# A change to a kernel

A Trainium2 kernel in raw Bass. Each change is traced through the code before it is run; then its result is given, and at the end why.

## The inputs

The reference program's inputs, by name, type and shape:

~~~text
x: float32 [16, 112, 256]
ctx_1024: float32 [16, 375, 256]
mask_Bx1xS2_ik1: int32 [16, 1, 375]
L0_xattn_Wq: float32 [256, 256]
L0_xattn_bq: float32 [256]
L0_xattn_Wk: float32 [256, 256]
L0_xattn_bk: float32 [256]
L0_xattn_Wv: float32 [256, 256]
L0_xattn_bv: float32 [256]
L0_xattn_Wo: float32 [256, 256]
L0_xattn_bo: float32 [256]
L0_xattn_g0: float32 [256]
L0_xattn_beta0: float32 [256]
L0_ffn_gate_w: float32 [256, 8]
L0_ffn_gate_b: float32 [8]
L0_ffn_rw1: float32 [8, 256, 512]
L0_ffn_rb1: float32 [8, 512]
L0_ffn_rw2: float32 [8, 256, 512]
L0_ffn_rb2: float32 [8, 512]
L0_ffn_rw3: float32 [8, 512, 256]
L0_ffn_rb3: float32 [8, 256]
L0_ffn_sw1: float32 [2, 256, 512]
L0_ffn_sb1: float32 [2, 512]
L0_ffn_sw2: float32 [2, 256, 512]
L0_ffn_sb2: float32 [2, 512]
L0_ffn_sw3: float32 [2, 512, 256]
L0_ffn_sb3: float32 [2, 256]
L1_xattn_Wq: float32 [256, 256]
L1_xattn_Wk: float32 [256, 256]
L1_xattn_Wv: float32 [256, 256]
L1_xattn_Wo: float32 [256, 256]
L1_ffn_W: float32 [256, 256]
L1_ffn_b: float32 [256]
L1_ffn_V_r: float32 [256, 32]
L1_ffn_C: float32 [256, 32]
~~~

## The kernel

This version passes the check below. Parts that the changes do not touch are left out, as marked.

~~~python
from contextlib import ExitStack
import concourse.bass as bass
from concourse import mybir
F32 = mybir.dt.float32
BF16 = mybir.dt.bfloat16
I32 = mybir.dt.int32
ALU = mybir.AluOpType
AX_X = mybir.AxisListType.X
ACT = mybir.ActivationFunctionType
P = 128
B, S, D = 16, 112, 256
K = 375
KC = 125
NKC = K // KC
KP = (NKC - 1) * KC + P
C = D // P
G = 4
NG = B // G
GS = G * S
E, SE, H = 8, 2, 512
HM = H // P
NH, HD = 16, 16
NT_E = B * S // P
NTILE = 2 * B * S // P + E
REGION = B * S + P
ROWS = E * REGION + E * P
IDLE = E * REGION - (NTILE - E) * P
NV = 10
# ... lines 29 to 38 left out
def wait_alone(eng, always, semaphore, value):
    value = eng.to_reg(value)
    eng.wait_ge(always, 1)
    eng.wait_ge(semaphore, value)
def first_layer(nc, ctx, stages, then, dram, x_res, xh_moe, weight1, weight2, slots, expert_row, row_base, weights, mhalf, ps, bank, ident, ones, tiles_ready, scattered, new_semaphore, pool_semaphore, block):
    def sb(name, shape, dt=F32):
        return ctx.enter_context(nc.sbuf_tensor(name, shape, dt))
# ... lines 46 to 48 left out
    (ctxT, ctxn, mask_i, drop, keep, sc, scm, probs, pT, uT, qT, xhT, xh), (wk1, wv1, cT, ka, kr, va), (sw1, sw2, sw3, gluT) = stages
# ... lines 50 to 77 left out
    x1T = sb("x1T", [P, C, GS])
    lg_row = sb("lg_row", [E, GS])
    silu = sb("silu", [P, 2, GS])
    iota = sb("iota", [S, E])
    before = sb("before", [S, S])
    lower = sb("lower", [S, E, E])
    steps = sb("steps", [S, NT_E])
    tiles = sb("tiles", [S, NTILE])
# ... lines 86 to 108 left out
    first = sb("first", [S, E])
    started = sb("started", [S, E - 1, NTILE])
    unused = sb("unused", [S, E - 1])
    expert_f = sb("expert_f", [S, NTILE])
    base_f = sb("base_f", [S, NTILE])
    total = sb("total", [S, 1])
    used = sb("used", [S, NTILE])
    pad_f = sb("pad_f", [P, E])
    pads = sb("pads", [P, E], I32)
    s = {n: sem(n) for n in (
# ... lines 119 to 123 left out
        "lr_ps", "lr_ready", "l_ps", "l_read", "p12_ps", "silu_ready", "glu_ready", "sh_ps", "sh_read", "sb3_added",
        "k_ps", "k1_ready", "k_read", "k2_ready", "k3_ready", "v_ps", "v_ready", "va_ready",
# ... lines 126 to 134 left out
    experts, second = then(s)
    @block.sync
    def _(sp):
        for dst, name in ((wq_t, "wq_t"), (wk_t, "wk_t")):
            sp.dma_start(dst, dram[name].rearrange("(c p) n -> p c n", p=P)).then_inc(s["qk_in"], 16)
        def load_inputs(i):
            sp.dma_start(x_res[:, i * G:(i + 1) * G, :], dram["x"][i * G:(i + 1) * G].rearrange("b s d -> s b d")).then_inc(s[f"x_in{i}"], 16)
        def load_context(i, j):
            b = i * G + j
            sp.dma_start(ctxT[:, j, :, :], dram["ctx_t"][b].rearrange("(c p) k -> p c k", p=P)).then_inc(s[f"ctx_in{j}"], 16)
            sp.dma_start(ctxn[:, j, :, :], dram["ctx"][b].rearrange("(c p) d -> p c d", p=KC)).then_inc(s[f"ctx_in{j}"], 16)
        def load_keyed(b):
            sp.dma_start(cT[:, b % 3, :, :], dram["ctx_t"][b].rearrange("(c p) k -> p c k", p=P)).then_inc(s[f"cT_in{b % 3}"], 16)
        def keyed(b):
            sp.wait_ge(s["k3_ready"], b + 1)
            sp.dma_start(dram["kscr"][b].rearrange("s p x -> p s x"), ka[:, b % 2, :, :, :].rearrange("p s c k -> p s (c k)")).then_inc(s[f"k_out{b % 2}"], 16)
            if b < NV:
                sp.wait_ge(s["v_ready"], b + 1)
                sp.dma_start(dram["vscr"][b], va[:, b % 2, :, :, :].rearrange("p c h d -> p (c h d)")).then_inc(s[f"v_out{b % 2}"], 16)
            if b + 3 < B:
                sp.wait_ge(s["k_ps"], b + 1)
                if b < NV:
                    sp.wait_ge(s["v_ps"], b + 1)
                load_keyed(b + 3)
        load_inputs(0)
        load_context(0, 0)
        load_context(0, 1)
# ... lines 162 to 164 left out
        load_context(0, 2)
        load_keyed(1)
        load_context(0, 3)
        load_keyed(2)
        load_inputs(1)
        for dst, name in ((g0_b, "g0"), (beta_b, "beta0")):
            sp.dma_start(dst[:], dram[name].rearrange("(o n) -> o n", o=1).to_broadcast([S, D])).then_inc(s["small_in"], 16)
# ... lines 172 to 174 left out
        sp.dma_start(sb3_b[:], dram["sb3"].rearrange("(o e) n -> o e n", o=1).to_broadcast([S, SE, D])).then_inc(s["small_in"], 16)
        for j in range(G):
            sp.wait_ge(s["u_ps"], j + 1)
            load_context(1, j)
            keyed(j)
            if j < 3:
                dst, name = ((sw1, "sw1"), (sw2, "sw2"), (sw3, "sw3"))[j]
                sp.dma_start(dst[:], dram[name].rearrange("e (c p) n -> p e c n", p=P)).then_inc(s["shared_in"], 16)
        for dst, name in ((before, "before"), (iota, "iota"), (lower, "lower"), (steps, "steps"), (tiles, "tiles"), (region, "region"), (partition, "partition")):
            sp.dma_start(dst[:], dram[name]).then_inc(s["route_in"], 16)
        sp.wait_ge(s["zeros_ready"], 1)
        sp.dma_start(dram["xg"][E * REGION:ROWS, :].rearrange("(t p) d -> p t d", p=P),
                     zeros[:].unsqueeze(1).to_broadcast([P, E, D])).then_inc(s["idle_rows"], 16)
        load_inputs(2)
        load_inputs(3)
        for i in range(1, NG - 1):
            for j in range(G):
                sp.wait_ge(s["u_ps"], i * G + (j + 1))
                load_context(i + 1, j)
# ... lines 194 to 199 left out
        def load_weights(dst, name, sign):
            for e in range(E):
                sp.dma_start(dst[:, e, :, :], dram[name][e].rearrange("(c p) n -> p c n", p=P)).then_inc(s[sign], 16)
        load_weights(rw1, "rw1", "rw_in")
        keyed(12)
        load_weights(rw2, "rw2", "rw_in")
        for b in range(13, B):
            keyed(b)
        for q in range(2):
            sp.wait_ge(s[f"k_out{q}"], 16 * (B // 2))
# ... lines 210 to 216 stand in the diff
        n = Count()
        def load_mask(b):
            pool.dma_start(mask_i[:, b % 2, :], dram["mask"][b].to_broadcast([S, K])).then_inc(s[f"mask_in{b % 2}"], 16)
        def mask(b):
            j = b % G
            pool.wait_ge(s[f"mask_in{b % 2}"], (b // 2 + 1) * 16)
            if b >= G:
                pool.wait_ge(s["max_ready"], b - G + 1)
            pool.tensor_scalar(drop[:, j, :], mask_i[:, b % 2, :], 0.0, None, ALU.is_equal).then_inc(s["pool"], 1)
            pool.wait_ge(s["pool"], n())
            if b + 2 < B:
                load_mask(b + 2)
            pool.tensor_scalar(keep[:, j, :], drop[:, j, :], -1.0, 1.0, ALU.mult, ALU.add).then_inc(s["kept"], 1)
            pool.wait_ge(s["kept"], b + 1)
            pool.tensor_scalar(add[:, j, :], drop[:, j, :], NEG, None, ALU.mult).then_inc(s["keep_ready"], 1)
        def power(what, i):
            pool.wait_ge(s["mv_ready"], NORMS[what, i] + 1)
            pool.tensor_scalar(rstd[:], mv[:, :, 1], EPS, None, ALU.add).then_inc(s["pool"], 1)
            pool.wait_ge(s["pool"], n())
            pool.tensor_tensor(rstd[:], rstd[:], mhalf[:], ALU.pow).then_inc(s["rstd_ready"], 1)
        def add_bias(i):
            pool.wait_ge(s["sb3_ready"], 2)
            pool.wait_ge(s["xh1_ready"], (i + 1) * G)
            pool.tensor_tensor(x_res[:, i * G:(i + 1) * G, :], x_res[:, i * G:(i + 1) * G, :],
                               sb3_b[:, 0, :].unsqueeze(1).to_broadcast([S, G, D]), ALU.add).then_inc(s["sb3_added"], 1)
# ... lines 242 to 246 left out
        power("x", 0)
        for b in range(G):
            mask(b)
        pool.memset(va[:], 1.0).then_inc(s["va_ready"], 1)
# ... lines 251 to 253 left out
        pool.wait_ge(s["sb3_ready"], 1)
        pool.tensor_scalar(sb3_b[:, 0, :], sb3_b[:, 0, :], 1.0 / SE, None, ALU.mult).then_inc(s["sb3_ready"], 1)
        def scatter(i):
            pool.wait_ge(s["slots_ready"], i + 1)
            for b in range(i * G, (i + 1) * G):
                for k in range(2):
                    pool.indirect_dma_start(out=dram["xg"], out_offset=bass.IndirectOffsetOnAxis(ap=places[0:S, k, b:b + 1], axis=0),
# ... lines 261 to 269 stand in the diff
            power("h", i)
            add_bias(i)
            if 1 <= i < NG - 1:
                scatter(i - 1)
        scatter(NG - 1)
        pool.wait_ge(s["zeros_ready"], 1)
        pool.wait_ge(s["pads_ready"], 1)
        for e in range(E):
            pool.indirect_dma_start(out=dram["xg"], out_offset=bass.IndirectOffsetOnAxis(ap=pads[:, e:e + 1], axis=0),
                                    in_=zeros[:], in_offset=None).then_inc(scattered, 16)
        experts["gpsimd"](pool, second["ones"])
        second["gpsimd"](pool, n)
    @block.vector
    def _(v):
# ... lines 284 to 295 left out
        def normalized(what, i, dst, sign):
            v.wait_ge(s["mv_ready"], NORMS[what, i] + 1)
            v.wait_ge(s["rstd_ready"], NORMS[what, i] + 1)
            for j in range(G):
                V.tensor_scalar(dst(j), x_res[:, i * G + j, :], mv[:, j, 0:1], rstd[:, j:j + 1],
# ... lines 301 to 347 left out
        def scaled(i, at):
            v.wait_ge(s["rstd_ready"], NORMS["a", i] + 1)
            for j in range(G):
                v.wait_ge(done, at - (G - 1 - j))
                V.scalar_tensor_tensor(o_sb[:, j, :], o_sb[:, j, :], rstd[:, j:j + 1], beta_b[:], ALU.mult, ALU.add).then_inc(done, 1)
                n()
        def added(i, at):
            for j in range(G):
                v.wait_ge(done, at - (G - 1 - j))
# ... lines 357 to 363 left out
        def glu(i, m):
# ... lines 365 to 367 left out
            V.scalar_tensor_tensor(gluT[:, m, :], bank[up_in(i, m)[1]][:, 0:GS], sb12[:, 1, m:m + 1], silu[:, m % 2, :],
                                   ALU.add, ALU.mult).then_inc(s["glu_ready"], 1)
        def shared_out(i, j):
# ... lines 371 to 373 left out
            V.scalar_tensor_tensor(x_res[:, b, :], bank[j % 2][0:S, 0:D], 1.0 / SE, x_res[:, b, :], ALU.mult, ALU.add).then_inc(s["sh_read"], 1)
# ... lines 375 to 383 left out
        def wide(ap):
            return ap.unsqueeze(2).to_broadcast([S, G, E])
        def over_tokens(ap):
            return ap.unsqueeze(1).to_broadcast([S, G, E])
# ... lines 388 to 425 left out
        def slotted(i):
# ... lines 427 to 438 left out
            for k, one in enumerate((one1, one2)):
# ... lines 440 to 444 left out
        def tiles_of_experts():
# ... lines 446 to 450 left out
            V.tensor_tensor(over[:], count[:].unsqueeze(2).to_broadcast([S, E, NT_E]),
                            steps[:].unsqueeze(1).to_broadcast([S, E, NT_E]), ALU.is_gt).then_inc(done, 1)
# ... lines 453 to 455 left out
            V.tensor_tensor(prod[:], lower[:], ntile[:].unsqueeze(1).to_broadcast([S, E, E]), ALU.mult).then_inc(done, 1)
            v.wait_ge(done, n())
            V.tensor_reduce(first[:], prod[:], axis=AX_X, op=ALU.add).then_inc(done, 1)
            v.wait_ge(done, n())
            V.tensor_tensor(started[:], tiles[:].unsqueeze(1).to_broadcast([S, E - 1, NTILE]),
                            first[:, 1:E].unsqueeze(2).to_broadcast([S, E - 1, NTILE]), ALU.is_ge).then_inc(done, 1)
# ... lines 462 to 464 left out
            V.tensor_copy(expert_row[:], expert_f[0:1, :]).then_inc(tiles_ready, 1)
            V.tensor_scalar(unused[:], ntile[:, 0:E - 1], -float(P), float(REGION), ALU.mult, ALU.add).then_inc(done, 1)
            v.wait_ge(done, n())
            V.tensor_tensor(started[:], started[:], unused[:].unsqueeze(2).to_broadcast([S, E - 1, NTILE]), ALU.mult).then_inc(done, 1)
# ... lines 469 to 471 left out
            V.tensor_tensor(total[:], first[:, E - 1:E], ntile[:, E - 1:E], ALU.add).then_inc(done, 1)
# ... lines 473 to 481 left out
            V.tensor_copy(row_base[:], base_f[0:1, :]).then_inc(tiles_ready, 1)
        def slots_of_outputs():
            V.scalar_tensor_tensor(shift[:], first[:], float(P), region[0:S, :], ALU.mult, ALU.subtract).then_inc(done, 1)
            v.wait_ge(done, n())
            for k, one in enumerate((one1, one2)):
                V.tensor_tensor(moved[:], one[:], shift[:].unsqueeze(1).to_broadcast([S, B, E]), ALU.mult).then_inc(done, 1)
# ... lines 488 to 531 left out
        at = n.now()
        scaled(0, at)
        at = n.now()
        added(0, at)
        hidden_stats(0)
        hidden_normalized(0)
        for i in range(1, NG):
# ... lines 539 to 572 left out
            at = n.now()
            glu(i - 1, 6)
            scaled(i, at)
            at = n.now()
# ... lines 577 to 579 left out
            added(i, at)
# ... lines 581 to 611 left out
        experts["vector"](v)
        second["vector"](v, n)
    @block.scalar
    def _(a):
        A = nc.scalar.activation
        for dst, name in ((wv_t, "wv_t"), (wo, "wo0")):
            a.dma_start(dst, dram[name].rearrange("(c p) n -> p c n", p=P)).then_inc(s["fold_in"], 16)
# ... lines 619 to 621 left out
        def turned_over(what, i, dst):
            for c in range(C):
                a.wait_ge(s["T_ps"], TURNS[what, i] * C + (c + 1))
                A(dst[:, c, :], bank[6 + c][:, 0:GS], ACT.Copy).then_inc(s["T_ready"], 1)
        def queries(i):
            for m in range(C):
                a.wait_ge(s["q_ps"], i * C + (m + 1))
                A(qT[:, m, :], bank[4 + m][:, 0:GS], ACT.Identity, bias=bqk[:, m:m + 1]).then_inc(s["q_ready"], 1)
        def gates_in_rows(i):
            a.wait_ge(s["lr_ps"], i + 1)
            A(lg_row[:], bank[6][0:E, 0:GS], ACT.Identity, bias=gb[:, 0:1]).then_inc(s["lr_ready"], 1)
        def exps(b):
            j = b % G
            a.wait_ge(s["max_ready"], b + 1)
            A(probs[:, b % 2, :], scm[:, b % 2, :], ACT.Exp, bias=nmx[:, j:j + 1], accum_out=rsum[:, j:j + 1]).then_inc(s["p_ready"], 1)
        def p_out(b):
# ... lines 638 to 640 left out
            A(pT[:, b % 2, :], bank[6][0:KC, 0:NKC * S], ACT.Copy).then_inc(s["pT_ready"], 1)
        def silus(i, m):
# ... lines 643 to 645 left out
            A(silu[:, m % 2, :], bank[up_in(i, m)[0]][:, 0:GS], ACT.Silu, bias=sb12[:, 0, m:m + 1]).then_inc(s["silu_ready"], 1)
        def keys(b):
            a.wait_ge(s["k_ps"], b + 1)
            if b >= 2:
                a.wait_ge(s[f"k_out{b % 2}"], b // 2 * 16)
            A(ka[:, b % 2, 0, :, :], ps[:, 2:4, 0:KP], ACT.Copy).then_inc(s["k1_ready"], 1)
        def values(b):
            a.wait_ge(s["v_ps"], b + 1)
            if b >= 2:
                a.wait_ge(s[f"v_out{b % 2}"], b // 2 * 16)
            A(va[:, b % 2, 0:2, :, 0:HD], bank[2][0:KC, :].rearrange("p (c h d) -> p c h d", c=2, d=HD), ACT.Copy)
            A(va[:, b % 2, 2, :, 0:HD], bank[3][0:KC, 0:D].rearrange("p (h d) -> p h d", d=HD), ACT.Copy).then_inc(s["v_ready"], 1)
# ... lines 658 to 664 left out
        a.wait_ge(s["va_ready"], 1)
# ... lines 666 to 678 left out
        def gates_up(i):
            a.wait_ge(s["sub_ready"], i + 1)
            A(gates[:], gates[:], ACT.Exp).then_inc(s["exp_ready"], 1)
        for i in range(1, NG):
# ... lines 683 to 704 left out
            if b < NV:
                values(b)
            if i + 1 < NG:
                for b in range(i * G + 1, (i + 1) * G):
                    keys(b)
                    if b < NV:
                        values(b)
        turned_over("h", NG - 1, x1T)
        gates_in_rows(NG - 1)
        gates_up(NG - 1)
        keys(13)
        keys(14)
        silus(NG - 1, 0)
# ... lines 718 to 724 stand in the diff
        mm = nc.tensor.matmul
        def turn_over(what, i, src):
            for c in range(C):
                for j in range(G):
                    last = nc.tensor.transpose(bank[6 + c][:, j * S:(j + 1) * S], src(j)[:, c * P:(c + 1) * P], ident[0:S, 0:S])
                last.then_inc(s["T_ps"], 1)
        def inputs_in(i):
# ... lines 732 to 740 left out
            for m in range(C):
                for c in range(C):
                    last = mm(bank[4 + m][:, 0:GS], wqk[:, c, m * P:(m + 1) * P], xhT[:, c, :], start=c == 0, stop=c == C - 1)
# ... lines 744 to 749 left out
        def scores(b):
            i, j = divmod(b, G)
# ... lines 752 to 757 left out
        def gated(i):
# ... lines 759 to 763 left out
            for c in range(C):
                last = mm(bank[6][0:E, 0:GS], gw[:, c, :], x1T[:, c, :], start=c == 0, stop=c == C - 1)
# ... lines 766 to 770 left out
        def p_T(b):
            t.wait_ge(s["p_ready"], b + 1)
            t.wait_ge(s["pT_ready"], b)
            for k in range(NKC):
                last = nc.tensor.transpose(bank[6][0:KC, k * S:(k + 1) * S], probs[:, b % 2, k * KC:(k + 1) * KC], ident[0:S, 0:S])
            last.then_inc(s["pT_ps"], 1)
        def u(b):
# ... lines 778 to 780 left out
            for m in range(C):
                for k in range(NKC):
                    last = mm(bank[7][:, m * S:(m + 1) * S], ctxn[:, j, k, m * P:(m + 1) * P], pT[:, b % 2, k * S:(k + 1) * S],
                              start=k == 0, stop=k == NKC - 1)
# ... lines 785 to 790 left out
        def up(i, m):
            if m == 0:
                t.wait_ge(s["shared_in"], 48)
                t.wait_ge(s["sh_read"], i * G)
            elif i < NG - 1:
                t.wait_ge(s["glu_ready"], i * U + m)
            elif m > 1:
                t.wait_ge(s["glu_ready"], i * U + (m - 1))
            e, h = divmod(m, HM)
            for k, w in enumerate((sw1, sw2)):
                for c in range(C):
                    last = mm(bank[up_in(i, m)[k]][:, 0:GS], w[:, e, c, h * P:(h + 1) * P], x1T[:, c, :], start=c == 0, stop=c == C - 1)
            last.then_inc(s["p12_ps"], 1)
        def down(i, j):
# ... lines 805 to 807 left out
            else:
                t.wait_ge(s["sh_read"], b - 1)
            for m in range(U):
                e, h = divmod(m, HM)
                last = mm(bank[j % 2][0:S, 0:D], gluT[:, m, j * S:(j + 1) * S], sw3[:, e, h, :], start=m == 0, stop=m == U - 1)
            last.then_inc(s["sh_ps"], 1)
        def keys(b):
            t.wait_ge(s[f"cT_in{b % 3}"], (b // 3 + 1) * 16)
            t.wait_ge(s["k_read"], b)
            t.wait_ge(s["v_ready"], min(b, NV))
# ... lines 818 to 821 left out
        def values(b):
            t.wait_ge(s["k_read"], b + 1)
            for k in range(NKC):
                for c in range(C):
                    last = mm(bank[2 + k // 2][0:KC, (k % 2) * D:(k % 2 + 1) * D], cT[:, b % 3, c, k * KC:(k + 1) * KC],
                              wv1[:, c, :], start=c == 0, stop=c == C - 1)
            last.then_inc(s["v_ps"], 1)
# ... lines 829 to 882 left out
        for i in range(1, NG):
# ... lines 884 to 914 left out
            if b < NV:
                values(b)
            down(i - 1, 0)
            if i + 1 < NG:
# ... lines 919 to 924 left out
                if b + 2 < NV:
                    values(b + 2)
                keys(b + 3)
                if b + 3 < NV:
# ... lines 929 to 946 left out
        t.wait_ge(s["sh_read"], B)
        t.wait_ge(s["k_read"], B)
        t.wait_ge(s["v_ready"], NV)
        t.wait_ge(s["slots_ready"], NG)
        t.wait_ge(s["rw_in"], 3 * 16 * E)
        experts["tensor"](t)
        second["tensor"](t)
def routed_experts(nc, tensors, dram, expert_row, row_base, weights, ps, bank, ident, always, tiles_ready, scattered, new_semaphore, pool_semaphore):
    def sem(name):
        return new_semaphore(name)
    rw1, rw2, rw3 = weights
    h1, h2, act1, glu, rows, rowsT, rb12, rb3, y, gT = tensors
    s = {n: sem("c_" + n) for n in (
        "rows_in0", "rows_in1", "rT_ps", "rT_ready", "p1_ps", "p2_ps", "h1_ready", "silu_ready", "h2_ready",
        "glu_ready", "gT_ps", "gT_ready", "y_ps", "y_ready", "bias_in0", "bias_in1")}
# ... lines 962 to 984 stand in the diff
        def load_bias(n, q):
            e = pool.value_load(expert_row[0:1, bass.ds(n, 1)], min_val=0, max_val=E - 1)
            pool.dma_start(rb3[:, q, :], dram["rb3"][bass.ds(e, 1), :].to_broadcast([P, D])).then_inc(s[f"rb3_in{q}"], 16)
        def store(n, q):
            wait_alone(pool, always, s["y_ready"], n + 1)
            pool.dma_start(yscr[bass.ds(n * P, P), :], y[:, q, :]).then_inc(s[f"y_out{q}"], 16)
        for q in range(2):
            load_bias(q, q)
        with pool.Fori(0, NTILE // 2 - 1) as i:
# ... lines 994 to 999 left out
        for q in range(2):
            pool.wait_ge(s[f"y_out{q}"], 16 * (NTILE // 2))
    def vector(v):
# ... lines 1003 to 1021 left out
        front(2, 0, 1)
        back(1, 1, None)
        with v.Fori(1, NTILE // 2 - 1) as i:
            front(i * 2 + 1, 1, i)
            back(i * 2, 0, i)
            front(i * 2 + 2, 0, i + 1)
            back(i * 2 + 1, 1, i)
# ... lines 1029 to 1035 stand in the diff
            A(rowsT[:, q, :], bank[0][:, 0:C * P], ACT.Copy).then_inc(s["rT_ready"], 1)
        def gT_out(n, q):
            a.wait_ge(s["gT_ps"], n + 1)
            A(gT[:, q, :], bank[5], ACT.Copy).then_inc(s["gT_ready"], 1)
        def silu(n, q):
            a.wait_ge(s["h1_ready"], n + 1)
            A(act1[:, q, :], h1[:, q, :], ACT.Silu).then_inc(s["silu_ready"], 1)
# ... lines 1043 to 1053 stand in the diff
    def tensor(t):
        mm = nc.tensor.matmul
        def rows_T(n, q, turn):
            t.wait_ge(s[f"rows_in{q}"], (turn + 1) * 16)
            if not (isinstance(n, int) and n == 0):
                t.wait_ge(s["rT_ready"], n)
            for c in range(C):
                last = nc.tensor.transpose(bank[0][:, c * P:(c + 1) * P], rows[:, q, c * P:(c + 1) * P], ident[:])
            last.then_inc(s["rT_ps"], 1)
        def up(n, q):
            e = t.value_load(expert_row[0:1, bass.ds(n, 1)], min_val=0, max_val=E - 1)
            t.wait_ge(s["rT_ready"], n + 1)
            for k, (w, sign) in enumerate(((rw1, "p1_ps"), (rw2, "p2_ps"))):
# ... lines 1067 to 1074 left out
        def down(n, q):
            e = t.value_load(expert_row[0:1, bass.ds(n, 1)], min_val=0, max_val=E - 1)
# ... lines 1077 to 1093 left out
        with t.Fori(1, NTILE // 2 - 1) as i:
# ... lines 1095 to 1102 left out
def second_layer(nc, tensors, first, routed, dram, out, x_res, weight1, weight2, slots, mhalf, ps, bank, ident, new_semaphore, pool_semaphore):
    DEPTH = 3 * 2 * HD
    QUAD = 4
    yscr, kscr, vscr, qscr = (dram[n] for n in ("yscr", "kscr", "vscr", "qscr"))
    ((wv1, cT, qst, vt, va, yg, xh, xhT, qa, qr, pT, outT, heads, res, mxh, mr, mparts, mT, rec),
     (wq1, wo1, wf, vrT, cfT, bf_b, identb, stat, mv, rstd, kst)) = tensors
    s = {n: new_semaphore("d_" + n) for n in (
        "weights_in", "wf_ps", "wf_ready", "identb_ready", "below_in", "scaled", "added", "mixed", "xh_ready",
        "q_ps", "q1_ready", "q_read", "q2_ready", "q3_ready", "q_out", "qs_in0", "qs_in1",
# ... lines 1112 to 1115 left out
    s.update({n: first[n] for n in ("mv_ready", "rstd_ready", "T_ps", "T_ready", "dve", "pool", "cT_in0", "cT_in1", "cT_in2", "wv1_in",
                                    "va_ready", "v_ps", "v_ready", "v_out0", "v_out1", "k_out0", "k_out1")})
# ... lines 1118 to 1123 left out
    def blocks_in(b):
        i, j = divmod(b, G)
# ... lines 1126 to 1137 left out
        return bank[6 + j % 2][:, D:D + C * S].rearrange("p (c t) -> p c t", c=C)
    def queries_counted(i):
        return G + i * C
    def queries_in(b):
        i, j = divmod(b, G)
        if i == 0:
            return s[f"qs_in{j % 2}"], (j // 2 + 1) * 6 * 16
# ... lines 1145 to 1170 stand in the diff
            sp.dma_start(cT[:, m % 3, :, :], dram["ctx_t"][b].rearrange("(c p) k -> p c k", p=P)).then_inc(s[f"cT_in{m % 3}"], 16)
        def load_values(b):
            sp.dma_start(vt[:, b % 2, :, :, :].rearrange("p c h d -> p (c h d)"), vscr[b]).then_inc(s[f"v_in{b % 2}"], 16)
        def no_rows(slot):
# ... lines 1175 to 1190 stand in the diff
            sp.wait_ge(s["below_in"], 2 * 16)
            for k in range(3):
                sp.dma_start(qst[DEPTH + k:DEPTH + k + 1, i % 2, :, j * S:(j + 1) * S], mT[k * NH:(k + 1) * NH, b % 2, :]).then_inc(s[f"mrow_in{b % 2}"], 16)
        def results(i):
            for j in range(G):
                sp.wait_ge(s["res_ready"], i * G + (j + 1))
# ... lines 1197 to 1218 stand in the diff
            if b + 1 < B:
                maxima(b + 1)
            if j == 3 and i:
                results(i - 1)
        results(NG - 1)
        for j in range(G):
            sp.wait_ge(s[f"res_out{j}"], 16 * NG)
    def add_bias(pool, i):
        pool.wait_ge(s["xh_ready"], (NORMS["f", i] + 1) * G)
        pool.wait_ge(s["weights_in"], 16 * 6)
        nc.gpsimd.tensor_tensor(x_res[:, i * G:(i + 1) * G, :], x_res[:, i * G:(i + 1) * G, :],
# ... lines 1230 to 1236 stand in the diff
            if i:
                pool.wait_ge(s[f"y_in{j}"], i * 32)
            for k in range(2):
                pool.indirect_dma_start(out=yg[:, b % (2 * G), k, :], out_offset=None, in_=yscr,
                                        in_offset=bass.IndirectOffsetOnAxis(ap=slots[0:S, k, b:b + 1], axis=0)).then_inc(s[f"y_in{j}"], 16)
        def rstd_of_batch(j):
            pool.wait_ge(s["mv_ready"], FIRST_NORM + j + 1)
# ... lines 1244 to 1251 left out
        def combine(i):
            for j in range(G):
                b = i * G + j
                for k in range(2):
# ... lines 1256 to 1259 left out
                    nc.gpsimd.tensor_tensor(x_res[:, b, :], x_res[:, b, :], yg[:, b % (2 * G), k, :], ALU.add).then_inc(s["added"], 1)
        def split_queries(i):
# ... lines 1262 to 1264 left out
            nc.gpsimd.tensor_copy(qa[:, 1, :, :], qr[:]).then_inc(s["q2_ready"], 1)
            pool.wait_ge(s["q2_ready"], G + i)
            nc.gpsimd.tensor_tensor(qa[:, 2, :, :], qr[:], qa[:, 1, :, :], ALU.subtract).then_inc(s["q3_ready"], 1)
# ... lines 1268 to 1294 left out
    def vector(v, n):
        V, done = nc.vector, s["dve"]
        def combined(j):
            v.wait_ge(s[f"y_in{j}"], 32)
            V.scalar_tensor_tensor(x_res[:, j, :], yg[:, j, 0, :], weight1[:, j:j + 1], x_res[:, j, :], ALU.mult, ALU.add).then_inc(s["mixed"], 1)
            v.wait_ge(s["mixed"], 2 * j + 1)
            V.scalar_tensor_tensor(x_res[:, j, :], yg[:, j, 1, :], weight2[:, j:j + 1], x_res[:, j, :], ALU.mult, ALU.add).then_inc(s["mixed"], 1)
# ... lines 1302 to 1308 left out
        def rest_of_first(j):
            at = slice(j * S, (j + 1) * S)
            v.wait_ge(s["q1_ready"], j + 1)
            V.scalar_tensor_tensor(qr[:, :, at], first_q(j), 0.25, qa[:, 0, :, at], ALU.mult, ALU.subtract).then_inc(s["q_read"], 1)
            v.wait_ge(s["q_read"], j + 1)
            V.tensor_copy(qa[:, 1, :, at], qr[:, :, at]).then_inc(s["q2_ready"], 1)
            v.wait_ge(s["q2_ready"], j + 1)
            V.tensor_tensor(qa[:, 2, :, at], qr[:, :, at], qa[:, 1, :, at], ALU.subtract).then_inc(s["q3_ready"], 1)
# ... lines 1317 to 1332 left out
        def rest_of_queries(i):
            for m in range(C):
                v.wait_ge(s["q1_ready"], queries_counted(i - 1) + (m + 1))
                if m == 0:
                    v.wait_ge(s["q3_ready"], G + i - 1)
                V.scalar_tensor_tensor(qr[:, m, :], bank[2 + m][:, 0:GS], 0.25, qa[:, 0, m, :], ALU.mult, ALU.subtract).then_inc(s["q_read"], 1)
# ... lines 1339 to 1353 left out
        def turned(b):
# ... lines 1355 to 1357 left out
            V.tensor_copy(mT[:, b % 2, :], ps[0:3 * NH, 0, 0:S // 2].bitcast(BF16)).then_inc(s["mT_ready"], 1)
        def finish(b):
            v.wait_ge(s["out_ps"], b + 1)
            out_ps = bank[2][0:S, :].rearrange("p (h d) -> p h d", d=32)
            V.reciprocal(rec[:].unsqueeze(2), out_ps[:, :, HD:HD + 1]).then_inc(s["heads_ready"], 1)
            v.wait_ge(s["heads_ready"], b * 2 + 1)
            V.tensor_tensor(heads[:, b, :].rearrange("p (h d) -> p h d", d=HD), out_ps[:, :, 0:HD],
                            rec[:].unsqueeze(2).to_broadcast([S, NH, HD]), ALU.mult).then_inc(s["heads_ready"], 1)
# ... lines 1366 to 1377 left out
        v.wait_ge(s["weights_in"], 16 * 6)
# ... lines 1379 to 1408 left out
        for b in range(B):
# ... lines 1410 to 1421 left out
            elif what == "q" and i > 1:
# ... lines 1423 to 1435 left out
            elif what == "o":
                attended(i)
            elif what == "f":
# ... lines 1439 to 1446 left out
        normalized(NG - 1, NORMS["f", NG - 1])
        results(NG - 1)
    def scalar(a):
        A = nc.scalar.activation
        def late_values(b):
            lo, hi = late_banks(b)
# ... lines 1453 to 1461 stand in the diff
            A(xhT[:, :, at], first_T(j), ACT.Copy).then_inc(s["T_ready"], 1)
            a.wait_ge(s["q_ps"], j + 1)
            A(qa[:, 0, :, at], first_q(j), ACT.Copy, scale=0.25).then_inc(s["q1_ready"], 1)
        def turned_over(what, i):
            for c in range(C):
                a.wait_ge(s["T_ps"], TN + TURNS[what, i] * C + (c + 1))
                A(xhT[:, c, :], bank[c][:, 0:GS], ACT.Copy).then_inc(s["T_ready"], 1)
        def queries(i):
            for m in range(C):
                a.wait_ge(s["q_ps"], queries_counted(i - 1) + (m + 1))
                if m == 0 and i == 1:
                    for q in range(2):
                        a.wait_ge(s[f"qs_in{q}"], G // 2 * 6 * 16)
                elif m == 0:
                    a.wait_ge(s["q_out"], (i - 1) * 16)
                A(qa[:, 0, m, :], bank[2 + m][:, 0:GS], ACT.Copy, scale=0.25).then_inc(s["q1_ready"], 1)
        def scaled(i, js):
            for j in js:
                b = i * G + j
                a.wait_ge(s[f"y_in{j}"], (i + 1) * 32)
                for k, w in enumerate((weight1, weight2)):
                    A(yg[:, b % (2 * G), k, :], yg[:, b % (2 * G), k, :], ACT.Copy, scale=w[:, b:b + 1]).then_inc(s["scaled"], 1)
        def exps(b, q):
            for k in range(NKC):
                a.wait_ge(s["st_ps"], (b * 4 + q) * NKC + (k + 1))
                A(pT[:, q % 2, k, :], bank[4 + k][0:KC, 0:QUAD * S], ACT.Exp).then_inc(s["p_ready"], 1)
        def keep_outputs(b):
            a.wait_ge(s["pv_ps"], b + 1)
            A(outT[:].rearrange("p q t -> p (q t)"), bank[7][:, 0:GS], ACT.Copy).then_inc(s["outT_ready"], 1)
        def store_queries(i):
            a.wait_ge(s["q3_ready"], G + i)
            a.dma_start(qscr[i].rearrange("s p x -> p s x"), qa[:].rearrange("p s c t -> p s (c t)")).then_inc(s["q_out"], 16)
        def load_queries(i):
            a.wait_ge(s["q_out"], i * 16)
            for r, k in enumerate((0, 0, 0, 1, 1, 2)):
                a.dma_start(qst[r * HD:(r + 1) * HD, i % 2, :, :].rearrange("p h t -> p (h t)"),
                            qscr[i, k].rearrange("(d g) x -> d (g x)", d=HD)).then_inc(s[f"qs_in{i % 2}"], 16)
        def load_values(b):
            a.wait_ge(s[f"v_out{b % 2}"], (b // 2 + 1) * 16)
            a.dma_start(vt[:, b % 2, :, :, :].rearrange("p c h d -> p (c h d)"), vscr[b]).then_inc(s[f"v_in{b % 2}"], 16)
        late_values(NV)
# ... lines 1503 to 1508 stand in the diff
        first_of_batch(2)
# ... lines 1510 to 1517 stand in the diff
            if b:
                keep_outputs(b - 1)
                if b + 1 < B:
                    load_values(b + 1)
            if b % G == 1 and b // G + 1 < NG:
                store_queries(b // G + 1)
# ... lines 1524 to 1530 left out
            if b + 4 < B:
                load_keys(a, b + 4)
# ... lines 1533 to 1542 left out
    def tensor(t):
        mm = nc.tensor.matmul
        def late_values(b):
            m = late_load(b)
            lo, hi = late_banks(b)
            t.wait_ge(s[f"cT_in{m % 3}"], (m // 3 + 1) * 16)
            if b == NV:
                t.wait_ge(s["wv1_in"], 2 * 16)
            t.wait_ge(s["v_ready"], b - 1)
            for k in range(NKC):
                for c in range(C):
                    last = mm(bank[lo if k < 2 else hi][0:KC, (k % 2) * D:(k % 2 + 1) * D], cT[:, m % 3, c, k * KC:(k + 1) * KC],
                              wv1[:, c, :], start=c == 0, stop=c == C - 1)
            last.then_inc(s["v_ps"], 1)
        def first_of_batch(j):
            at = slice(j * S, (j + 1) * S)
# ... lines 1559 to 1565 left out
            for m in range(C):
                for c in range(C):
                    last = mm(first_q(j)[:, m, :], wq1[:, c, m * P:(m + 1) * P], xhT[:, c, at], start=c == 0, stop=c == C - 1)
# ... lines 1569 to 1574 left out
        def queries(i):
            t.wait_ge(s["T_ready"], TN + TURNS["q", i] * C + C)
            for m in range(C):
                for c in range(C):
                    last = mm(bank[2 + m][:, 0:GS], wq1[:, c, m * P:(m + 1) * P], xhT[:, c, :], start=c == 0, stop=c == C - 1)
# ... lines 1580 to 1586 left out
        def scores(b, g):
            i, j = divmod(b, G)
            for k in range(2):
                h = 2 * g + k
                last = mm(bank[2 * (g % 2) + k][0:S, 0:K], qst[0:DEPTH, i % 2, h, j * S:(j + 1) * S], kst[0:DEPTH, b % 4, h, 0:K], start=True, stop=True)
            last.then_inc(s["s_ps"], 1)
        def maxima_T(b):
            t.wait_ge(s["m_ready"], b * 4 + 4)
            nc.tensor.transpose(ps[0:3 * NH, 0, 0:S // 2].bitcast(BF16), mparts[:, b % 2, :, :].rearrange("p s h -> p (s h)"),
                                identb[0:S, 0:S]).then_inc(s["mT_ps"], 1)
        def arrived(b):
            t.wait_ge(s[f"k_in{b % 4}"], (b // 4 + 1) * 3 * 16 + 16)
            semaphore, value = queries_in(b)
            t.wait_ge(semaphore, value)
        def transposed(b, q):
            i, j = divmod(b, G)
            for k in range(NKC):
                if b or q:
                    t.wait_ge(s["p_ready"], (b * 4 + (q - 1)) * NKC + (k + 1))
                for h in range(QUAD):
                    last = mm(bank[4 + k][:, h * S:(h + 1) * S], kst[:, b % 4, QUAD * q + h, k * KC:k * KC + P],
                              qst[:, i % 2, QUAD * q + h, j * S:(j + 1) * S], start=True, stop=True)
                last.then_inc(s["st_ps"], 1)
        def outputs(b, q):
            t.wait_ge(s["p_ready"], (b * 4 + q) * NKC + NKC)
            for k in range(NKC):
                for h in range(QUAD):
                    last = mm(bank[7][32 * h:32 * h + HD + 1, q * S:(q + 1) * S], vt[:, b % 2, k, QUAD * q + h, :],
                              pT[:, q % 2, k, h * S:(h + 1) * S], start=k == 0, stop=k == NKC - 1)
# ... lines 1616 to 1622 left out
        t.wait_ge(s["weights_in"], 16 * 6)
# ... lines 1624 to 1626 left out
        late_values(NV)
        late_values(NV + 1)
        late_values(NV + 2)
        first_of_batch(0)
        late_values(NV + 3)
        first_of_batch(1)
        late_values(NV + 4)
        first_of_batch(2)
        late_values(NV + 5)
        first_of_batch(3)
        arrived(0)
        t.wait_ge(s["v_ready"], B)
# ... lines 1639 to 1656 left out
        for b in range(B):
# ... lines 1658 to 1708 left out
            elif what == "o":
                project("o", i, wo1, "o_ps")
            elif what == "f":
# ... lines 1712 to 1715 left out
            elif what == "o":
                t.wait_ge(s["x3_ready"], i * G + G)
            elif what == "f":
# ... lines 1719 to 1728 left out
    return {"ahead": ahead, "sync": sync, "ones": ones_beside_values, "gpsimd": gpsimd, "vector": vector, "scalar": scalar, "tensor": tensor}
def build_program(nc, dram, outs):
    with ExitStack() as ctx, ExitStack() as semaphores:
        def sb(name, shape, dt=F32):
            return ctx.enter_context(nc.sbuf_tensor(name, shape, dt))
# ... lines 1734 to 1737 left out
        ps = ctx.enter_context(nc.psum_tensor("ps", [P, 8, 512], F32))
        bank = [ps[:, k, :] for k in range(8)]
# ... lines 1740 to 1746 left out
        expert_row = sb("expert_row", [1, NTILE], I32)
        row_base = sb("row_base", [1, NTILE], I32)
        always, tiles_ready, scattered = sem("always"), sem("tiles_ready"), sem("scattered")
        nc.sync.sem_inc(always, 1)
        dram = dict(dram)
        for name, shape, dt in (
                ("xg", [ROWS, D], F32), ("yscr", [NTILE * P, D], F32), ("kscr", [B, 3, P, C * KP], BF16),
                ("vscr", [B, KC, NKC * NH * (HD + 1)], F32), ("qscr", [NG, 3, P, C * GS], BF16)):
            dram[name] = nc.dram_tensor(name, shape, dt, kind="Internal").ap()
# ... lines 1756 to 1762 stand in the diff
        with ExitStack() as lent:
            attention = named(lent, (
                ("ctxT", [P, G, C, KP], F32), ("ctxn", [KC, G, NKC, D], F32), ("mask_i", [S, 2, K], I32), ("drop", [S, G, K], F32),
                ("keep", [S, G, K], F32), ("sc", [S, 2, K], F32), ("scm", [S, 2, K], F32), ("probs", [S, 2, K], F32),
                ("pT", [KC, 2, NKC * S], F32), ("uT", [P, 2, C * S], F32), ("qT", [P, C, GS], F32), ("xhT", [P, C, GS], F32),
                ("xh", [S, G, D], F32)))
            named(lent, (("to_64K", [P, 336], F32),))
            projected = named(lent, (
                ("wk1", [P, C, D], F32), ("wv1", [P, C, D], F32), ("cT", [P, 3, C, KP], F32), ("ka", [P, 2, 3, C, KP], BF16),
                ("kr", [P, C, KP], F32), ("va", [KC, 2, NKC, NH, HD + 1], F32)))
        weights = named(ctx, (("rw1", [P, E, C, H], F32), ("rw2", [P, E, C, H], F32), ("rw3", [P, E, HM, D], F32)))
        lent = ExitStack()
        sw1, sw2, xh_moe, sw3, gluT = named(lent, (
            ("sw1", [P, SE, C, H], F32), ("sw2", [P, SE, C, H], F32), ("xh_moe", [S, B, D], F32), ("sw3", [P, SE, HM, D], F32),
            ("gluT", [P, SE * HM, GS], F32)))
        def then(first):
# ... lines 1779 to 1782 left out
            ahead = named(ctx, (
                ("wq1", [P, C, D], F32), ("wo1", [P, C, D], F32), ("wf", [P, C, D], F32), ("vrT", [32, D], F32), ("cfT", [32, D], F32),
                ("bf_b", [S, D], F32), ("identb", [P, P], BF16), ("d_stat", [S, G, 6], F32), ("d_mv", [S, G, 2], F32),
                ("d_rstd", [S, G], F32), ("kst", [P, 4, NH, KP], BF16)))
            experts, routed = routed_experts(nc, of_experts, dram, expert_row, row_base, weights, ps, bank, ident, always,
                                             tiles_ready, scattered, sem, sem)
            return experts, second_layer(nc, (own, ahead), first, routed, dram, outs["out"], x_res, weight1, weight2, slots, mhalf,
                                         ps, bank, ident, sem, sem)
        block = ctx.enter_context(nc.Block())
        first_layer(nc, lent, (attention, projected, (sw1, sw2, sw3, gluT)), then, dram, x_res, xh_moe, weight1, weight2,
                    slots, expert_row, row_base, weights, mhalf, ps, bank, ident, ones, tiles_ready, scattered, sem, sem, block)
def lay_out(inputs):
# ... lines 1795 to 1800 left out
    out = {
        "x": a["x"], "ctx": a["ctx_1024"], "ctx_t": ctx_t, "mask": a["mask_Bx1xS2_ik1"],
# ... lines 1803 to 1806 left out
    by_feature = np.arange(D).reshape(NH // C, C, HD).transpose(1, 2, 0).reshape(-1)
    out["wk1_t"], out["wq1_t"] = (t(a[x1 + n][by_feature]) for n in ("Wk", "Wq"))
    out["wf_t"], out["vr_t"], out["cf_t"], out["bf"] = t(a[f1 + "W"]), t(a[f1 + "V_r"]), t(a[f1 + "C"]), a[f1 + "b"]
    out["one_rows"] = np.full((P - 3 * 2 * HD, NH * KP // 2), 0x3F803F80, np.uint32).view(np.float32)
    out["no_rows"] = np.zeros((P - 3 * 2 * HD, NH * GS // 2), np.float32)
# ... lines 1812 to 1817 left out
    out["tiles"] = np.tile(np.arange(NTILE, dtype=np.float32), (S, 1))
# ... lines 1819 to 1826 left out
def kernel(**inputs):
# ... lines 1828 to 1832 left out
    dram = {name[3:]: nc.dram_tensor(name, a.shape, mybir.dt.from_np(a.dtype), kind="ExternalInput").ap()
# ... lines 1834 to 1838 left out
~~~

## The check

Each version is built for the chip and then run in the instruction-level simulator with its race detector on. The run must end, and the outputs must be finite and agree with the reference within bounds. A version can fail by a data race, a semaphore race, a deadlock, NaN or inf, wrong values, a read of memory that it has not written, or a refusal by the build. The simulator fills memory that was never written with NaN and refuses most reads of bytes that still belong to an earlier tile. The race detector takes semaphore waits and drains, with what follows from them, as order. Queue order serves between TensorE's matmuls and transposes, except in the row-tile case below; on another engine it does not order a compute instruction's write after an earlier compute instruction's read, whatever the distance. It also counts as data races, when nothing orders them, two engines on one PSUM bank and 32-partition quadrant, reads included; two matmuls from different row tiles of one tiling mode into one bank and quadrant; and two Pool instructions in which different Q7 cores both read or both write the same 16 partitions, the cores being counted from each operand's start partition. A wait on an engine's compute instruction covers its earlier compute instructions. Most reads of SBUF or PSUM bytes last written under another tensor's name are refused, padding included.

## Change 1, to the kernel above

~~~diff
--- before.py
+++ after.py
@@ -210,7 +210,7 @@
             sp.wait_ge(s[f"v_out{q}"], 16 * (NV // 2))
         load_weights(rw3, "rw3", "rw_in")
         sp.wait_ge(s["idle_rows"], 16)
-        experts["sync"](sp, second["ahead"])
+        experts["sync"](sp)
         second["sync"](sp)
     @block.gpsimd
     def _(pool):
@@ -261,9 +261,13 @@
                                             in_=xh_moe[:, b, :], in_offset=None).then_inc(scattered, 16)
         for i in range(NG):
             if i + 1 < NG:
-                for j in range(G):
+                mask((i + 1) * G)
+                if i == 0:
+                    power("x", 1)
+                for j in range(1, G):
                     mask((i + 1) * G + j)
-                power("x", i + 1)
+                if i:
+                    power("x", i + 1)
             else:
                 scatter(i - 1)
             power("a", i)
@@ -718,7 +722,7 @@
         keys(15)
         for m in range(1, U):
             silus(NG - 1, m)
-        experts["scalar"](a)
+        experts["scalar"](a, second["ahead"])
         second["scalar"](a)
     @block.tensor
     def _(t):
@@ -962,23 +966,26 @@
     s.update({n: pool_semaphore("c_" + n) for n in ("y_out0", "y_out1", "rb3_in0", "rb3_in1")})
     xg, yscr = dram["xg"], dram["yscr"]
     LAST = NTILE - 1
-    def sync(sp, ahead):
+    def sync(sp):
         sp.wait_ge(tiles_ready, 2)
         sp.wait_ge(scattered, 16 * (2 * B + E))
-        def load(n, q):
-            at = sp.value_load(row_base[0:1, n:n + 1], min_val=0, max_val=ROWS - P)
-            if n >= 2:
+        def load(n, q, first=False):
+            at = sp.value_load(row_base[0:1, bass.ds(n, 1)], min_val=0, max_val=ROWS - P)
+            if not first:
                 sp.wait_ge(s["rT_ps"], n - 1)
             sp.dma_start(rows[:, q, :], xg[bass.ds(at, P), :]).then_inc(s[f"rows_in{q}"], 16)
-        def load_biases(n, q):
-            e = sp.value_load(expert_row[0:1, n:n + 1], min_val=0, max_val=E - 1)
-            if n >= 2:
+        def load_biases(n, q, first=False):
+            e = sp.value_load(expert_row[0:1, bass.ds(n, 1)], min_val=0, max_val=E - 1)
+            if not first:
                 sp.wait_ge(s["h2_ready"], n - 1)
             sp.dma_start(rb12[:, q, :], dram["rb12"][bass.ds(e, 1), :].to_broadcast([P, 2 * H])).then_inc(s[f"bias_in{q}"], 16)
-        for n in range(NTILE):
-            load(n, n % 2)
-            load_biases(n, n % 2)
-            ahead(sp, n)
+        for q in range(2):
+            load(q, q, True)
+            load_biases(q, q, True)
+        with sp.Fori(1, NTILE // 2) as i:
+            for q in range(2):
+                load(i * 2 + q, q)
+                load_biases(i * 2 + q, q)
     def gpsimd(pool, ones_beside_values):
         pool.wait_ge(tiles_ready, 2)
         pool.wait_ge(scattered, 16 * (2 * B + E))
@@ -1029,7 +1036,7 @@
         front(LAST, 1, NTILE // 2 - 1)
         back(LAST - 1, 0, NTILE // 2 - 1)
         back(LAST, 1, NTILE // 2 - 1)
-    def scalar(a):
+    def scalar(a, ahead):
         A = nc.scalar.activation
         def rowsT_out(n, q):
             a.wait_ge(s["rT_ps"], n + 1)
@@ -1043,11 +1050,11 @@
         rowsT_out(0, 0)
         rowsT_out(1, 1)
         silu(0, 0)
-        with a.Fori(0, NTILE // 2 - 1) as i:
-            for k in range(2):
-                rowsT_out(i * 2 + 2 + k, k)
-                gT_out(i * 2 + k, k)
-                silu(i * 2 + 1 + k, 1 - k)
+        for n in range(NTILE - 2):
+            rowsT_out(n + 2, n % 2)
+            gT_out(n, n % 2)
+            silu(n + 1, 1 - n % 2)
+            ahead(a, n)
         gT_out(LAST - 1, 0)
         silu(LAST, 1)
         gT_out(LAST, 1)
@@ -1145,26 +1152,38 @@
         return s[f"qs_in{i % 2}"], (G // 2 + (i + 1) // 2) * 6 * 16
     def late_load(b):
         return B + b - NV
+    def load_key_copies(eng, b, part):
+        first_copy, n = ((0, 3), (3, 2), (5, 1))[part]
+        eng.dma_start(kst[first_copy * HD:(first_copy + n) * HD, b % 4, :, :].rearrange("p h t -> p (h t)"),
+                      kscr[b].rearrange("s (d g) x -> (s d) (g x)", d=HD)[0:n * HD, :]).then_inc(s[f"k_in{b % 4}"], 16)
     def load_keys(eng, b):
-        to = kst[:, b % 4, :, :].rearrange("p h t -> p (h t)")
-        parts = kscr[b].rearrange("s (d g) x -> (s d) (g x)", d=HD)
-        for first_copy, n in ((0, 3), (3, 2), (5, 1)):
-            eng.dma_start(to[first_copy * HD:(first_copy + n) * HD, :], parts[0:n * HD, :]).then_inc(s[f"k_in{b % 4}"], 16)
-    def ahead(sp, n):
+        for part in range(3):
+            load_key_copies(eng, b, part)
+    def load_first_queries(eng, j, copies):
+        eng.wait_ge(s["q3_ready"], j + 1)
+        for r in copies:
+            k = (0, 0, 0, 1, 1, 2)[r]
+            eng.dma_start(qst[r * HD:(r + 1) * HD, 0, :, j * S:(j + 1) * S],
+                          qa[:, k, :, j * S:(j + 1) * S]).then_inc(s[f"qs_in{j % 2}"], 16)
+    def ahead(eng, n):
         if n == 2:
-            sp.wait_ge(first["sh_read"], B)
+            eng.wait_ge(first["sh_read"], B)
+            for q in range(2):
+                eng.wait_ge(s[f"k_out{q}"], B // 2 * 16)
         if 2 <= n < 5:
             dst, name = ((wq1, "wq1_t"), (wo1, "wo1_t"), (wf, "wf_t"))[n - 2]
-            sp.dma_start(dst[:], dram[name].rearrange("(c p) n -> p c n", p=P)).then_inc(s["weights_in"], 16)
+            eng.dma_start(dst[:], dram[name].rearrange("(c p) n -> p c n", p=P)).then_inc(s["weights_in"], 16)
         elif 5 <= n < 7:
             dst, name = ((vrT, "vr_t"), (cfT, "cf_t"))[n - 5]
-            sp.dma_start(dst[:], dram[name]).then_inc(s["weights_in"], 16)
+            eng.dma_start(dst[:], dram[name]).then_inc(s["weights_in"], 16)
         elif n == 7:
-            sp.dma_start(bf_b[:], dram["bf"].rearrange("(o n) -> o n", o=1).to_broadcast([S, D])).then_inc(s["weights_in"], 16)
-        elif n >= 8 and n % 2 == 0 and (n - 8) // 2 < 4:
-            b = (n - 8) // 2
-            load_keys(sp, b)
-            sp.dma_start(kst[DEPTH:P, b, :, :].rearrange("p h t -> p (h t)").bitcast(F32), dram["one_rows"]).then_inc(s[f"k_in{b}"], 16)
+            eng.dma_start(bf_b[:], dram["bf"].rearrange("(o n) -> o n", o=1).to_broadcast([S, D])).then_inc(s["weights_in"], 16)
+        elif 8 <= n < 24:
+            b, part = divmod(n - 8, 4)
+            if part < 3:
+                load_key_copies(eng, b, part)
+            else:
+                eng.dma_start(kst[DEPTH:P, b, :, :].rearrange("p h t -> p (h t)").bitcast(F32), dram["one_rows"]).then_inc(s[f"k_in{b}"], 16)
     def sync(sp):
         def load_context(b):
             m = late_load(b)
@@ -1175,16 +1194,11 @@
             sp.dma_start(qst[DEPTH:P, slot, :, :].rearrange("p h t -> p (h t)").bitcast(F32), dram["no_rows"]).then_inc(s["below_in"], 16)
         def store_values(b):
             sp.wait_ge(s["v_ready"], b + 1)
-            sp.dma_start(vscr[b], va[:, b % 2, :, :, :].rearrange("p c h d -> p (c h d)")).then_inc(s[f"v_out{b % 2}"], 16)
-            if b + 3 < B:
-                load_context(b + 3)
+            sp.dma_start(vscr[b], va[:, b - NV, :, :, :].rearrange("p c h d -> p (c h d)")).then_inc(s[f"v_out{b % 2}"], 16)
         def first_queries(j):
-            sp.wait_ge(s["q3_ready"], j + 1)
             if j >= 2:
                 sp.wait_ge(s[f"qs_in{j % 2}"], j // 2 * 6 * 16)
-            for r, k in enumerate((0, 0, 0, 1, 1, 2)):
-                sp.dma_start(qst[r * HD:(r + 1) * HD, 0, :, j * S:(j + 1) * S],
-                             qa[:, k, :, j * S:(j + 1) * S]).then_inc(s[f"qs_in{j % 2}"], 16)
+            load_first_queries(sp, j, range(3) if j == 0 else range(6))
         def maxima(b):
             i, j = divmod(b, G)
             sp.wait_ge(s["mT_ready"], b + 1)
@@ -1197,22 +1211,22 @@
                 sp.dma_start(out[i * G + j], res[:, j, :]).then_inc(s[f"res_out{j}"], 16)
         sp.wait_ge(routed["p2_ps"], NTILE)
         sp.dma_start(wv1[:], dram["wv1_t"].rearrange("(c p) n -> p c n", p=P)).then_inc(s["wv1_in"], 16)
+        load_context(NV)
+        load_context(NV + 1)
+        no_rows(0)
+        load_context(NV + 2)
         for b in range(NV, NV + 3):
-            load_context(b)
-        no_rows(0)
-        store_values(NV)
-        store_values(NV + 1)
-        store_values(NV + 2)
+            sp.wait_ge(s["v_ps"], b + 1)
+            load_context(b + 3)
         first_queries(0)
+        first_queries(1)
         load_values(0)
-        store_values(NV + 3)
-        first_queries(1)
+        first_queries(2)
         load_values(1)
-        store_values(NV + 4)
-        first_queries(2)
+        first_queries(3)
         no_rows(1)
-        store_values(NV + 5)
-        first_queries(3)
+        for b in range(NV, B):
+            store_values(b)
         maxima(0)
         for b in range(B):
             i, j = divmod(b, G)
@@ -1230,7 +1244,7 @@
                                 bf_b[:].unsqueeze(1).to_broadcast([S, G, D]), ALU.add).then_inc(s["bf_added"], 1)
     def ones_beside_values(pool):
         pool.wait_ge(routed["p2_ps"], NTILE)
-        pool.memset(va[:], 1.0).then_inc(s["va_ready"], 1)
+        pool.memset(va[:, :, :, :, HD:HD + 1], 1.0).then_inc(s["va_ready"], 1)
     def gpsimd(pool, n):
         def gather(i, j):
             b = i * G + j
@@ -1453,9 +1467,8 @@
             if b == NV:
                 a.wait_ge(s["va_ready"], 2)
             a.wait_ge(s["v_ps"], b + 1)
-            a.wait_ge(s[f"v_out{b % 2}"], b // 2 * 16)
-            A(va[:, b % 2, 0:2, :, 0:HD], bank[lo][0:KC, :].rearrange("p (c h d) -> p c h d", c=2, d=HD), ACT.Copy)
-            A(va[:, b % 2, 2, :, 0:HD], bank[hi][0:KC, 0:D].rearrange("p (h d) -> p h d", d=HD), ACT.Copy).then_inc(s["v_ready"], 1)
+            A(va[:, b - NV, 0:2, :, 0:HD], bank[lo][0:KC, :].rearrange("p (c h d) -> p c h d", c=2, d=HD), ACT.Copy)
+            A(va[:, b - NV, 2, :, 0:HD], bank[hi][0:KC, 0:D].rearrange("p (h d) -> p h d", d=HD), ACT.Copy).then_inc(s["v_ready"], 1)
         def first_of_batch(j):
             at = slice(j * S, (j + 1) * S)
             a.wait_ge(s["T_ps"], FIRST_TURN + j + 1)
@@ -1503,6 +1516,7 @@
         late_values(NV + 1)
         late_values(NV + 2)
         first_of_batch(0)
+        load_first_queries(a, 0, range(3, 6))
         late_values(NV + 3)
         first_of_batch(1)
         late_values(NV + 4)
@@ -1510,8 +1524,6 @@
         late_values(NV + 5)
         first_of_batch(3)
         scaled(1, range(G))
-        for q in range(2):
-            a.wait_ge(s[f"k_out{q}"], B // 2 * 16)
         for b in range(B):
             what, i = blocks_in(b)
             exps(b, 0)
@@ -1756,7 +1768,7 @@
         with ExitStack() as lent:
             own = named(lent, (
                 ("d_wv1", [P, C, D], F32), ("d_cT", [P, 3, C, KP], F32), ("qst", [P, 2, NH, GS], BF16), ("vt", [KC, 2, NKC, NH, HD + 1], F32),
-                ("d_va", [KC, 2, NKC, NH, HD + 1], F32), ("yg", [S, 2 * G, 2, D], F32), ("d_xh", [S, G, D], F32), ("d_xhT", [P, C, GS], F32),
+                ("d_va", [KC, B - NV, NKC, NH, HD + 1], F32), ("yg", [S, 2 * G, 2, D], F32), ("d_xh", [S, G, D], F32), ("d_xhT", [P, C, GS], F32),
                 ("qa", [P, 3, C, GS], BF16), ("qr", [P, C, GS], F32), ("d_pT", [KC, 2, NKC, GS], F32), ("outT", [P, 4, S], F32),
                 ("heads", [S, B, D], F32), ("res", [S, G, D], F32), ("mxh", [S, NH], F32), ("mr", [S, 2, NH], F32),
                 ("mparts", [S, 2, 3, NH], BF16), ("mT", [3 * NH, 2, S], BF16), ("rec", [S, NH], F32)))
~~~

### Trace

1. The diff, in order.
 - Sync call: `experts["sync"](sp)` loses `ahead`.
 - Pool loop: `power("x", 1)` moves up after `mask(4)`; semaphores `pool`, `rstd_ready`.
 - Scalar call: gains `second["ahead"]`.
 - Experts sync: `load`/`load_biases` become a `Fori`; `rows`, `rb12`, `rows_in`, `bias_in`, `rT_ps`, `h2_ready`.
 - Experts scalar: the `Fori` becomes 34 unrolled trips with `ahead(a, n)`.
 - Second layer: `load_key_copies`, `load_first_queries` and `ahead` on any engine; `kst`, `qst`, `k_in`, `qs_in`, `weights_in`, `k_out`.
 - Second sync: reordered context loads, queries and stores; `cT_in`, `qs_in`, `v_out`.
 - `ones_beside_values`: only column HD of `va`.
 - Scalar `late_values`: the `v_out` wait goes; `va` is indexed `b - NV`. One load of query copies joins; the `k_out` waits move.
 - `d_va`: 2 slots become 6.

2. Constants: NTILE = 2*16*112/128 + 8 = 36, LAST = 35, NTILE//2 = 18, B - NV = 6, DEPTH = 96, KP = 378.

3. Experts sync. The first trips load n = 0 and 1 without waits. `Fori(1, 18)` gives n = 2 to 35. Trip i = 1 waits `rT_ps` 1 and 2, meaning tiles 0 and 1 are transposed; the last waits 33 and 34. A transpose of tile n-2 follows its own `rows_in` wait, so two loads never share a `rows_in` semaphore in flight. `h2_ready` gives the same values as the old static loop. `bass.ds(n, 1)` with integer or loop values is the form the Pool loop uses. This closes.

4. Experts scalar. The old loop over i = 0 to 16 gave `rowsT_out(2i+2+k, k)`, `gT_out(2i+k, k)`, `silu(2i+1+k, 1-k)`. With n = 2i+k the new calls match, for n = 0 to 33. `ahead` acts for n = 2 to 23: three weights, two small tensors, `bf_b`, six increments of `weights_in` in all, matching `16 * 6`. Keys: n = 8 to 23 gives four batches of three parts plus `one_rows`, so each `k_in{b}` reaches 64, the value `arrived` asks for.

5. Does ACT lack the waits that Sync had before writing the `ahead` tensors over the shared-expert buffers? `xh_moe`, lent with them, is read by scatter DMAs. At n = 2 ACT has passed `rowsT_out(4)`, which needs `rT_ps` 5. Those transposes waited on `rows_in`, whose DMAs Sync issued after `sp.wait_ge(scattered, 16 * (2 * B + E))` and after its earlier waits. `sh_read` 16 is waited directly, and `k_out` 128 orders the `kscr` reads. Order holds by transitivity.

6. Pool reordering. `power("x", 1)` at i = 0 runs after `mask(4)`, before masks 5 to 7. `n()` is taken in program order with each increment, so the `pool` values stay consistent. For i = 1 and 2 the order is as before. The hidden vector lines decide when `mv_ready` rises; the printed lines give no cycle.

7. First queries. For j = 0 Sync loads copies 0 to 2 and ACT copies 3 to 5, all on `qs_in0`; together 96. Can j = 2 mix in? Sync runs `sp.wait_ge(s[f"qs_in{j % 2}"], j // 2 * 6 * 16)`, which is 96, before issuing j = 2, so all six have landed. Similarly j = 3 on `qs_in1`. ACT waits `q3_ready` 1 after its own `first_of_batch(0)`, which supplies the `q1_ready` that `rest_of_first(0)` needs. No printed line makes a cycle.

8. Context loads. NV to NV+2 are loads m = 16, 17, 18, slots 1, 2, 0. Load m = 19 reuses slot 1 after `v_ps` 11, hence after its reader consumed m = 16. The last is b+3 = 15. One load per slot is in flight. Closed.

9. `d_va` growth: one slot is 3*16*17*4 = 3264 bytes, six are 19584. With 32-byte padding, `d_wv1` 2048 + `d_cT` 9088 + `qst` 28672 + `vt` 6528 puts `d_va` at 46336 to 65920. `rw1` and `rw2` end at 65536, so 384 bytes lie over `rw3` expert 0, if both groups start at one base. The memset waits only `p2_ps` 36, while the last `down` calls read `rw3`. Do they read expert 0? Tiles past those in use have passed all seven `started` thresholds, giving expert 7, and tiles 34 and 35 stand at the end. Expert 0's bytes are not read then, and early tiles precede on TensorE. A possible weakness only if the detector took the whole dynamic extent.

10. Partial memset: `va[..., HD]` gets ones, ACT fills `0:HD` for k = 0, 1 and k = 2. Every byte of a slot is written before its store, which waits `v_ready`. Closed.

11. Stores: `sp.dma_start(vscr[b], va[:, b - NV, ...]).then_inc(s[f"v_out{b % 2}"], 16)` in `for b in range(NV, B)`. Going in, `v_out0` and `v_out1` stand at 16*5 = 80. Stores 10, 12 and 14 go on `v_out0`, 11, 13 and 15 on `v_out1`. Between them Sync waits only `v_ready` 11 to 16.

12. What formerly separated store 10 from store 12? Scalar's removed `a.wait_ge(s[f"v_out{b % 2}"], b // 2 * 16)`: for b = 12 it asked 96, so `v_ready` 13, and thus store 12, followed store 10's completion. With six slots no reuse needs it, and it is gone. Stores 10, 12 and 14 may now be in flight together.

13. Does a reader depend on an intermediate value? ACT's `load_values(b)` does `a.wait_ge(s[f"v_out{b % 2}"], (b // 2 + 1) * 16)`: b = 10 asks 96 and b = 12 asks 112, b = 14 asks 128. The value 96 can be met by 8 increments of store 10 and 8 of store 12. The Trainium skill's DMA page states that completion is not FIFO per issuing engine, and that two in-flight DMAs sharing a semaphore let a wait pass before the first has landed. The same holds for b = 11 and 13 on `v_out1`. Nothing else printed awaits an individual store before `load_values(10)`.

14. Weighing: the `v_out` wait of 96 is ambiguous on every schedule, because no order separates the stores. The wait itself is where the race is met. The `rw3` overlap is weaker. The forecast is a semaphore race on `v_out0`.

Verdict before the run: it fails with a semaphore race (chance of passing: 10 in 100).

### Result

The version failed with a semaphore race.

~~~text
SemaphoreRace: Activation (I-4223) waits for semaphore $124 v_out0 >= 96, which can be met by SP (I-433) (incremented it to 96) and also by SP (I-441) (incremented it to 128): on hardware the wait may pass after either.
~~~

## Trying a fix

Steps 11 to 13 found it. Activation's `v_out0 >= 96` is `load_values(10)`; SP I-433 is store 10 (80 to 96) and I-441, reaching 128, is store 14. `store_values` must await the same semaphore's previous store; this also cures `v_out1`.

~~~diff
--- before.py
+++ after.py
@@ -1195,4 +1195,5 @@
         def store_values(b):
             sp.wait_ge(s["v_ready"], b + 1)
+            sp.wait_ge(s[f"v_out{b % 2}"], b // 2 * 16)
             sp.dma_start(vscr[b], va[:, b - NV, :, :, :].rearrange("p c h d -> p (c h d)")).then_inc(s[f"v_out{b % 2}"], 16)
         def first_queries(j):
~~~

Stores 10, 12 and 14 now follow waits for 80, 96 and 112, and the odd stores the same values on `v_out1`. Each later increment comes after those that a load counts. The new waits need only stores already issued, so no cycle arises. The remaining risk is a fault hidden so far: the `d_va` memset reaches 384 bytes over `rw3` expert 0, though the last tiles read expert 7. The chance of passing stays high. Chance of passing: 84 in 100.

The patched version passed the check.

The run confirms that the added wait removes the race and that no deadlock or other fault shows in the simulator; the patched version was not run on a chip. It cures the fault for both semaphores and keeps the six slots, but gives up the overlap of stores that share one. The wait for 80 orders nothing new. Waiting in `load_values` for the full 128 when `b >= NV` would keep that overlap. The forecast's 384 bytes rest on left-out lines, a common base being assumed.

## Why change 1 failed

The Trainium skill's DMA page gives the rule: when two DMAs in flight share a semaphore, a wait can pass before the earlier one has landed. Before the change, `a.wait_ge(s[f"v_out{b % 2}"], b // 2 * 16)` in `late_values` stood ahead of `v_ready`, so a slot's reuse wait also kept the stores apart. On hardware the wait may pass after either store (not run).

The trace in hindsight. Steps 11 to 13 decided it, and they hold: the shared counts, the removed wait and the ambiguous intermediate value.

Step 9 left an open doubt over `d_va` on `rw3`, resting on an assumed common base. The patched version keeps the six slots and the memset, so the check does not object there; that settles nothing about a chip. Step 6 rested on left-out vector lines, and the patched version keeps that Pool order too.

To carry over. When extra buffer slots let a reuse wait be removed, check whether it also kept DMAs that share a semaphore from being in flight together, and whether any reader still waits for an intermediate count rather than the total.
